# Masked attention, layer normalisation and a routed feed-forward over eight batches

A Trainium2 kernel in raw Bass, and a series of changes to it. Each change is traced through the code, then its result is given.

The kernel runs five engine queues under hand-written semaphores: a prologue, mainly for batch 0, then a body for each of eight batches, each with four head groups of four steps. Operands are split into a high and a low float32r part. For each group TensorE first computes logits whose row maxima VectorE reduces, and the transposed maxima return through DRAM into `qa`, so that ScalarE's exponentials of the second logits are shifted. `probs` feeds the accumulation in `pv_bank`, and the result goes through `pv_sb` and VectorE to normalisation and the feed-forward. TensorE shares `bankA` and `bankB` among projections, transposes and feed-forward products; each `take` names the semaphore count that frees the bank again.

## The inputs

The reference program's inputs, by name, type and shape:

~~~text
x: float32 [8, 256, 512]
ctx_2048: float32 [8, 256, 512]
mask_Bx1x2048_fk1: float32 [8, 1, 512]
g_xattn: float32 [1]
g_ffn: float32 [1]
L0_xattn_Wq: float32 [256, 256]
L0_xattn_bq: float32 [256]
L0_xattn_Wk: float32 [256, 256]
L0_xattn_bk: float32 [256]
L0_xattn_Wv: float32 [256, 256]
L0_xattn_bv: float32 [256]
L0_ffn_Wr: float32 [32, 512]
L0_ffn_U: float32 [32, 512, 16]
L0_ffn_V: float32 [32, 16, 512]
L0_ffn_attr: float32 [32, 32]
L0_ffn_Wa: float32 [1, 32]
~~~

## The kernel

This version passes the check below. Parts that the changes do not touch are left out, as marked.

~~~python
import concourse.bass as bass
from concourse import mybir
from contextlib import ExitStack
F32 = mybir.dt.float32
F32R = mybir.dt.float32r
ALU = mybir.AluOpType
ACT = mybir.ActivationFunctionType
AX_X = mybir.AxisListType.X
B, C, T = 8, 256, 512
D = 16
HG = 4
NG = 4
NT = T // 128
NC = C // 128
UNITS = HG * NT
E_, R = 32, 16
WU_COLS = E_ + E_ * R
FHALF = WU_COLS // 2
S0 = (FHALF - E_) // R
NEG = -1000000.0
EPS = 1e-5
LOAD_DMAS = 6
SENT = -3.0e38
PICK = 3.0e38
def build(nc, x, ctx_, mask, mask_cols, g_x, g_f, wqT, wkT, wvT, bq, bk, bv, wu, v2, attr, wa, out):
    with ExitStack() as st_:
        def sb(name, shape, dt=F32):
            return st_.enter_context(nc.sbuf_tensor(name, shape, dt))
        def sem(name):
            return st_.enter_context(nc.semaphore(name))
        def scratch(name, shape):
            return nc.dram_tensor(name, shape, F32, kind="Internal").ap()
# ... lines 33 to 124 left out
        def bank(name):
            return st_.enter_context(nc.psum_tensor(name, [128, 512], F32))
# ... lines 127 to 181 left out
        def wait(eng, s, value):
            if isinstance(value, int) and value <= 0:
                return
            eng.wait_ge(s, value)
        idle = {}
        def wait_apart(eng, place, *waits):
            for s, value in waits:
                wait(eng, s, value)
            eng.memset(carrier[0:1, place:place + 1], 0.0)
        def low_part(eng, lo, full, hi, done):
            eng.tensor_tensor(lo, full, hi.bitcast(F32), ALU.subtract).then_inc(done, 1)
        def before(b, g):
            return (b, g - 1) if g else (b - 1, NG - 1)
        def ahead(b, g):
            return (b, g + 2) if g < 2 else (b + 1, g - 2)
        MAX_BANKS = [v % 3 for v in range(NG * UNITS - 1)] + [1]
        def max_bank_of(g, u):
            return max_bank[MAX_BANKS[g * UNITS + u]]
        def max_bank_age(g, u):
            v = g * UNITS + u
            return next(n for n in range(1, NG * UNITS) if MAX_BANKS[v - n] == MAX_BANKS[v])
        MAX_SHARE = ((1, 1, 1, 1, 2), (1, 1, 1, 1, 0), (1, 1, 1, 1, 1), (1, 1, 1, 1, 1),
                     (1, 1, 1, 1, 0), (1, 1, 1, 1, 1), (0, 1, 0, 0, 0), (1, 0, 0, 1, 0))
        EARLY = 8
        FIRST_SHARE = ((2, 2, 2, 2, 0), (1, 1, 1, 1, 0), (1, 1, 1, 1, 1), (1, 1, 1, 1, 1),
                       (2, 1, 1, 1, 1), (1, 1, 1, 1, 0), (1, 1, 1, 1, 0), (1, 1, 1, 1, 0))
        assert sum(map(sum, MAX_SHARE)) == 2 * UNITS
        assert sum(map(sum, FIRST_SHARE)) == 3 * UNITS - EARLY
        def max_share(b, g, s, i, first):
            opening = first and g < 2
            places = [n for step in (FIRST_SHARE if opening else MAX_SHARE) for n in step]
# ... lines 213 to 217 left out
        def batches(eng, body, peeled=1):
            for b in range(peeled):
                body(b, b == 0, False, True)
            with eng.Fori(peeled, B - 2) as b:
                body(b, False, False, True)
            body(B - 2, False, False, False)
            body(B - 1, False, True, False)
        block = st_.enter_context(nc.Block())
        @block.sync
        def _(sp):
# ... lines 228 to 236 left out
            def load_mask(b):
                wait(sp, q_masked, b * 2)
                wait(sp, k_masked, b * 2)
                row = mask[bass.ds(b, 1)].rearrange("b o t -> (b o t)").partition_broadcast(128)
                sp.dma_start(mask_bc[:], row).then_inc(mask_loaded, 16)
            def load_xres(h):
                wait(sp, xp_done, h)
                sp.dma_start(x_res[:], x[bass.ds(h * 128, 128), :]).then_inc(xres_loaded, 16)
            def store_k(b, ct):
                wait(sp, k_split, b * 2 + (ct + 1))
                rows = k_parts[bass.ds((b * NC + ct) * 384, 384), :].rearrange("(r p) t -> p r t", p=128)
                twice = k_hi[:].bitcast(F32).unsqueeze(1).to_broadcast([128, 2, T])
                sp.dma_start(rows[:, 0::2], twice).then_inc(k_stored, 16)
                sp.dma_start(rows[:, 1], k_lo[:].bitcast(F32)).then_inc(k_stored, 16)
            def store_q(b, ct):
                wait(sp, q_split, b * 2 + (ct + 1))
                rows = q_parts[bass.ds((b * NC + ct) * 256, 256), :].rearrange("(r p) t -> p r t", p=128)
                sp.dma_start(rows[:, 0], q_hi[:].bitcast(F32)).then_inc(q_stored, 16)
                sp.dma_start(rows[:, 1], q_lo[:].bitcast(F32)).then_inc(q_stored, 16)
            def load_slot_side(b, g, side, src, parts, starts, mask_rows, stored):
                wait(sp, exp_logits, (b * NG + (g + 1 - NG)) * UNITS)
                if isinstance(b, int) and b == 0:
                    wait(sp, zeroed_v, g + 1)
                    wait(sp, zeroed_p, g + 1)
                rows = mask_rows[bass.ds(b * 4, 4), :].unsqueeze(1).to_broadcast([4, HG, T])
                sp.dma_start(side[64:68, g].bitcast(F32), rows).then_inc(slot_loaded[g], 16)
                wait(sp, stored, b * 64 + (g // 2 + 1) * 32)
                rows = src[bass.ds((b * NC + g // 2) * (parts * 128), parts * 128), :]\
                    .rearrange("(k h) t -> k h t", h=8)
# ... lines 266 to 273 left out
            def load_slot(b, g):
                load_slot_k(b, g)
                load_slot_q(b, g)
            def max_to_rows(b, g):
                G = b * NG + g
                wait(sp, max_T_copied, G + 1)
                rows = max_rows[bass.ds(G * 32, 32), :]
                sp.dma_start(rows, neg_max_T[:].bitcast(F32)).then_inc(max_stored, 16)
                wait(sp, max_stored, (G + 1) * 16)
                sp.dma_start(qa[96:98, g].bitcast(F32),
                             rows.rearrange("(h j tt) t -> h j (tt t)", h=2, j=HG)).then_inc(max_loaded[g], 16)
            def store_y(h):
                wait(sp, y_done, h + 1)
                sp.dma_start(out[bass.ds(h * 128, 128), :], y[:]).then_inc(y_stored, 16)
# ... lines 288 to 320 left out
            wait(sp, wk_split, 1)
            wait(sp, wv_split, 1)
            for k in range(NT):
                sp.dma_start(v2_sb[k], v2[k * 128:(k + 1) * 128, :]).then_inc(v2_loaded, 16)
            load_x(1)
            load_ctx(1)
            store_k(0, 1)
            store_q(0, 1)
            load_slot(0, 2)
            load_slot(0, 3)
            load_mask(1)
            max_to_rows(0, 0)
            wait(sp, v2_split, NT)
            def body(b, first, last, inputs_left):
                if not first:
                    load_slot(b, 3)
                if inputs_left:
                    load_ctx(b + 2)
                if not first:
                    load_xres(b * 2 - 1)
                    store_y(b * 2 - 2)
                max_to_rows(b, 1)
                if not last:
                    store_k(b + 1, 0)
                    store_q(b + 1, 0)
                    load_slot(b + 1, 0)
                max_to_rows(b, 2)
                if inputs_left:
                    load_x(b + 2)
                if not last:
                    load_slot(b + 1, 1)
                load_xres(b * 2)
                if not first:
                    store_y(b * 2 - 1)
                max_to_rows(b, 3)
                if not last:
                    store_k(b + 1, 1)
                    store_q(b + 1, 1)
                    load_slot(b + 1, 2)
                    max_to_rows(b + 1, 0)
                if inputs_left:
                    load_mask(b + 2)
            batches(sp, body)
            load_xres(B * 2 - 1)
            store_y(B * 2 - 2)
            store_y(B * 2 - 1)
            sp.wait_ge(y_stored, B * NC * 16)
        @block.gpsimd
        def _(pool):
            idle[pool] = pool.alloc_register("pool_idle")
            pool.reg_mov(idle[pool], 0)
            for g in (0, 1):
                pool.memset(qa[64:96, g].bitcast(F32), 0.0).then_inc(zeroed_p, 1)
            pool.wait_ge(zeroed_p, 2)
            pool.memset(minus_half[:], -0.5).then_inc(ident_ready, 1)
            pool.memset(minus_one[:], -1.0).then_inc(ident_ready, 1)
            pool.memset(eps_sb[:], EPS).then_inc(ident_ready, 1)
            pool.memset(ones[:], 1.0).then_inc(ident_ready, 1)
            pool.memset(ident[:], 0.0).then_inc(ident_ready, 1)
            pool.wait_ge(ident_ready, 5)
            pool.affine_select(out=ident[:], in_=ident[:], compare_op=ALU.not_equal, fill=1.0, base=0,
                               pattern=[[-1, 128]], channel_multiplier=1).then_inc(ident_ready, 1)
            def ln_x(b):
                wait(pool, mv_done, b * 2 + 2)
                wait(pool, xn_done, b * 2)
                pool.tensor_tensor(var_eps[:], mv[:, :, 1], eps_sb[:], ALU.add).then_inc(ln_step, 1)
                pool.tensor_tensor(neg_mean[:], mv[:, :, 0], minus_one[:], ALU.mult).then_inc(ln_step, 1)
                pool.wait_ge(ln_step, b * 4 + 2)
                pool.tensor_tensor(rstd[:], var_eps[:], minus_half[:], ALU.pow).then_inc(ln_step, 1)
                pool.wait_ge(ln_step, b * 4 + 3)
                pool.tensor_tensor(shift[:], neg_mean[:], rstd[:], ALU.mult).then_inc(ln_step, 1)
            def ln_xp(h):
                wait(pool, mv2_done, h + 1)
                wait(pool, h_done, h)
                pool.tensor_tensor(var_eps2[:], mv2[:, 1:2], eps_sb[:, 0:1], ALU.add).then_inc(ln2_step, 1)
                pool.tensor_tensor(neg_mean2[:], mv2[:, 0:1], minus_one[:, 0:1], ALU.mult).then_inc(ln2_step, 1)
                pool.wait_ge(ln2_step, h * 4 + 2)
                pool.tensor_tensor(rstd2[:], var_eps2[:], minus_half[:, 0:1], ALU.pow).then_inc(ln2_step, 1)
                pool.wait_ge(ln2_step, h * 4 + 3)
                pool.tensor_tensor(shift2[:], neg_mean2[:], rstd2[:], ALU.mult).then_inc(ln2_step, 1)
            def split_xn(b):
                wait(pool, q_proj, b * 2)
                for ct in range(NC):
                    pool.wait_ge(xn_hi_done, b * 2 + (ct + 1))
                    low_part(pool, xn_lo[:, ct], x_sb[:, ct], xn_hi[:, ct], xn_split)
            def split_ctx(b):
                for c in range(NC):
                    pool.wait_ge(ctx_hi_done, b * 2 + (c + 1))
                    low_part(pool, ctx_lo[:, c], ctx_sb[:, c], ctx_hi[:, c], ctx_split)
            def mask_q(b, ct):
                pool.wait_ge(q_biased, b * 2 + (ct + 1))
                pool.wait_ge(mask_loaded, b * 16 + 16)
                pool.tensor_tensor(qf[:], qf[:], mask_bc[:], ALU.mult).then_inc(q_masked, 1)
            def mask_k(b, ct):
                pool.wait_ge(k_biased, b * 2 + (ct + 1))
                pool.wait_ge(mask_loaded, b * 16 + 16)
                pool.tensor_tensor(kf[:], kf[:], mask_bc[:], ALU.mult).then_inc(k_masked, 1)
            def split_q(b, ct):
                pool.wait_ge(q_hi_done, b * 2 + (ct + 1))
                low_part(pool, q_lo[:], qf[:], q_hi[:], q_split)
            def split_k(b, ct):
                pool.wait_ge(k_hi_done, b * 2 + (ct + 1))
                low_part(pool, k_lo[:], kf[:], k_hi[:], k_split)
            def mask_columns(b):
                wait(pool, v_ready, b * NG)
                pool.tensor_tensor(carrier[0:1, 7:8], minus_half[0:1, 0:1], minus_half[0:1, 0:1], ALU.mult)
                pool.tensor_tensor(sm_cols[:], mcols[:, bass.ds(b * NT, NT)], ones[:], ALU.mult).then_inc(sm_ready, 1)
            def place_v(b, g):
                pool.wait_ge(v_biased_done, b * 2 + 2)
                if g == 0:
                    pool.wait_ge(sm_ready, b + 1)
                wait(pool, pv_step, (b * NG + (g + 1 - NG)) * NT)
                src = v_biased[:, :, g * HG * D:(g + 1) * HG * D].rearrange("p s (j d) -> p s j d", j=HG)
                sm = sm_cols[:].unsqueeze(2).unsqueeze(3).to_broadcast([128, NT, HG, D])
                pool.tensor_tensor(v_ext[:, g, :, :, 0:D], src, sm, ALU.mult).then_inc(v_ready, 1)
            ln_x(0)
            pool.wait_ge(wq_hi_done, 1)
            low_part(pool, wq_lo[:], wq_sb, wq_hi[:], wq_split)
            split_xn(0)
            mask_k(0, 0)
            split_k(0, 0)
            pool.wait_ge(wv_hi_done, 1)
            low_part(pool, wv_lo[:], wv_sb, wv_hi[:], wv_split)
            pool.wait_ge(wv_split, 1)
            for g in (2, 3):
                pool.memset(qa[64:96, g].bitcast(F32), 0.0).then_inc(zeroed_p, 1)
            pool.wait_ge(zeroed_p, NG)
            mask_k(0, 1)
            split_k(0, 1)
            mask_q(0, 1)
            split_q(0, 1)
            pool.memset(v_ext[:, :, :, :, D + 1:32], 0.0).then_inc(padded, 1)
            pool.memset(v_ext[:, :, :, :, D:D + 1], 1.0).then_inc(padded, 1)
            pool.wait_ge(small_consts, 80)
            mask_columns(0)
            for g in range(NG - 1):
                place_v(0, g)
            for k in range(NT):
                pool.wait_ge(v2_hi_done, k + 1)
                low_part(pool, v2_lo[:, k], v2_sb[k], v2_hi[:, k], v2_split)
            split_ctx(1)
            ln_x(1)
            def body(b, first, last, inputs_left):
                place_v(b, NG - 1)
                if not last:
                    mask_k(b + 1, 0)
                    split_xn(b + 1)
                    split_k(b + 1, 0)
                    mask_q(b + 1, 0)
                if not first:
                    ln_xp(b * 2 - 1)
                if not last:
                    split_q(b + 1, 0)
                    mask_columns(b + 1)
                    place_v(b + 1, 0)
                    place_v(b + 1, 1)
                    mask_k(b + 1, 1)
                    split_k(b + 1, 1)
                    mask_q(b + 1, 1)
                ln_xp(b * 2)
                if not last:
                    split_q(b + 1, 1)
                if inputs_left:
                    ln_x(b + 2)
                    split_ctx(b + 2)
                if not last:
                    place_v(b + 1, 2)
# ... lines 488 to 490 left out
        def _(act):
            def exp_unit(b, g, s, j):
                S = (b * NG + g) * NT + s
                if j == 0:
                    wait(act, pv_step, S - 1)
                act.wait_ge(exp_logits, S * HG + (j + 1))
                act.activation(probs[:, s % 2, j], exp_bank[j % 2][:], ACT.Exp).then_inc(exp_done, 1)
            def copy_max_T(b, g):
                G = b * NG + g
                act.wait_ge(max_T, G + 1)
                wait(act, max_stored, G * 16)
                act.activation(neg_max_T[:], bankB[0:2 * UNITS, 0:128], ACT.Copy).then_inc(max_T_copied, 1)
            def copy_pv(b, g):
                G = b * NG + g
                act.wait_ge(pv_step, G * NT + NT)
                wait(act, pv_T, G)
                act.activation(pv_sb[:], pv_bank[:], ACT.Copy).then_inc(pv_copied, 1)
            def normalise_x(b, ct):
                act.wait_ge(ln_step, b * 4 + 4)
                act.activation(x_sb[:, ct], x_sb[:, ct], ACT.Identity,
                               bias=shift[:, ct:ct + 1], scale=rstd[:, ct:ct + 1]).then_inc(xn_done, 1)
            def high_xn(b, ct):
                act.wait_ge(xn_done, b * 2 + (ct + 1))
                wait(act, q_proj, b * 2)
                act.activation(xn_hi[:, ct], x_sb[:, ct], ACT.Copy).then_inc(xn_hi_done, 1)
            def high_ctx(b, c):
                act.wait_ge(ctx_loaded, b * 16 + 16)
                wait(act, k_proj, b * 2)
                wait(act, v_proj, b * 2)
                act.activation(ctx_hi[:, c], ctx_sb[:, c], ACT.Copy).then_inc(ctx_hi_done, 1)
            def bias_q(b, ct):
                act.wait_ge(q_proj, b * 2 + (ct + 1))
                wait(act, q_stored, (b * 2 + ct) * 32)
                act.activation(qf[:], bankB[:], ACT.Identity, bias=bq_sb[:, ct:ct + 1], scale=0.25)\
                   .then_inc(q_biased, 1)
            def bias_k(b, ct, bank=bankB):
                act.wait_ge(k_proj, b * 2 + (ct + 1))
                wait(act, k_stored, (b * 2 + ct) * 32)
                act.activation(kf[:], bank[:], ACT.Identity, bias=bk_sb[:, ct:ct + 1])\
                   .then_inc(k_biased, 1)
            def high_q(b, ct):
                act.wait_ge(q_masked, b * 2 + (ct + 1))
                act.activation(q_hi[:], qf[:], ACT.Copy).then_inc(q_hi_done, 1)
            def high_k(b, ct):
                act.wait_ge(k_masked, b * 2 + (ct + 1))
                act.activation(k_hi[:], kf[:], ACT.Copy).then_inc(k_hi_done, 1)
            def normalise_xp(h):
                act.wait_ge(ln2_step, h * 4 + 4)
                wait(act, h_T, h)
                act.activation(h_sb[:], xp[:], ACT.Identity, bias=shift2[:], scale=rstd2[:]).then_inc(h_done, 1)
            def high_hT(h):
                act.wait_ge(h_T, h + 1)
                wait(act, ffn_in, h * 2)
                act.activation(hT_hi[:], bankA[:], ACT.Copy).then_inc(hT_hi_done, 1)
            def exp_scores(h):
                act.wait_ge(neg_top_done, h + 1)
                act.activation(escore[:], scores[:, 0:E_], ACT.Exp, bias=neg_top[:], accum_out=esum[:])\
                   .then_inc(escore_done, 1)
            def high_zT(h):
                act.wait_ge(z_T, h + 1)
                wait(act, ffn_out, h)
                act.activation(zT_hi[:], bankA[:], ACT.Copy).then_inc(zT_hi_done, 1)
            def high_weights(loaded, value, full, hi, done):
                act.wait_ge(loaded, value)
                act.activation(hi, full, ACT.Copy).then_inc(done, 1)
            high_ctx(0, 0)
            high_ctx(0, 1)
# ... lines 558 to 566 left out
            act.wait_ge(bq_scaled, 1)
            bias_q(0, 0)
            high_q(0, 0)
            act.wait_ge(small_consts, 80)
            act.activation(tanh_g[:], gates[:], ACT.Tanh).then_inc(tanh_done, 1)
            high_weights(wu_loaded, 16, wu_sb, wu_hi[:], wu_hi_done)
            act.wait_ge(aw_step, 2)
            act.activation(aw_th[:], aw_lin[:], ACT.Tanh, scale=0.5).then_inc(tanh_done, 1)
            bias_k(0, 1, bankA)
            bias_q(0, 1)
            high_k(0, 1)
            high_q(0, 1)
            for k in range(NT):
                high_weights(v2_loaded, 16 * NT, v2_sb[k], v2_hi[:, k], v2_hi_done)
            high_ctx(1, 0)
            high_ctx(1, 1)
            copy_max_T(0, 0)
            def body(b, first, last, inputs_left):
                for g in range(NG):
                    late, half = b * 2 - 2 + g // 2, b * 2 - 1 + g // 2
                    even, ffn = g % 2 == 0, g >= 2 or not first
                    for s in range(NT):
                        for j in range(HG):
                            exp_unit(b, g, s, j)
                            if even:
                                if s == (2 if first and g == 0 else 0) and j == 2:
                                    copy_max_T(b, g + 1)
                                if s == 0 and j == 2 and not first:
                                    high_zT(late)
                                if s == 0 and j == 3 and (g or not first):
                                    copy_pv(*before(b, g))
                                if s == 0 and j < 2 and g == 0 and not last:
                                    normalise_x(b + 1, j)
                                if s == 1 and j in (1, 3) and g == 0 and not last:
                                    high_xn(b + 1, j // 2)
                                if s == 1 and j == 0 and not last:
                                    bias_k(b + 1, g // 2)
                                if s == 2 and j == 1 and not last:
                                    high_k(b + 1, g // 2)
                                if s == 3 and j == 0 and not last:
                                    bias_q(b + 1, g // 2)
                            else:
                                if s == 0 and j == 0 and not last:
                                    high_q(b + 1, g // 2)
                                if s == 0 and j == 1 and ffn:
                                    normalise_xp(half)
                                if s < 2 and j == 2 and g == 3 and inputs_left:
                                    high_ctx(b + 2, s)
                                if s == 0 and j == 3:
                                    copy_pv(*before(b, g))
                                if s == 1 and j == 0 and ffn:
                                    high_hT(half)
                                if s == (2 if first and g == 1 else 1) and j == 1 and (g == 1 or not last):
                                    copy_max_T(*((b, 2) if g == 1 else (b + 1, 0)))
                                if s == 2 and j == 0 and ffn:
                                    exp_scores(half)
                                if s == 3 and j == 2 and g == 3 and last:
                                    high_zT(half)
            batches(act, body, peeled=2)
            copy_pv(B - 1, NG - 1)
            normalise_xp(B * 2 - 1)
            high_hT(B * 2 - 1)
            exp_scores(B * 2 - 1)
            high_zT(B * 2 - 1)
        @block.vector
        def _(dve):
            idle[dve] = dve.alloc_register("dve_idle")
            dve.reg_mov(idle[dve], 0)
            def x_stats(b, ct):
                if ct == 0:
                    dve.wait_ge(x_loaded, b * 16 + 16)
                    wait(dve, xn_done, b * 2)
                dve.bn_stats(stats[:, ct], x_sb[:, ct]).then_inc(stats_done, 1)
            def x_mean_var(b):
                for ct in range(NC):
                    wait_apart(dve, ct, (stats_done, b * 2 + (ct + 1)))
                    dve.bn_aggr(mv[:, ct], stats[:, ct]).then_inc(mv_done, 1)
            def bias_v(b, i):
                dve.wait_ge(v_proj, b * 2 + (i + 1))
                wait(dve, v_ready, b * NG)
                dve.tensor_tensor(v_biased[:, 2 * i:2 * i + 2], (bankA, bankB)[i][:].rearrange("p (s c) -> p s c", s=2),
                                  bv_sb[:].unsqueeze(1).to_broadcast([128, 2, C]), ALU.add)\
                   .then_inc(v_biased_done, 1)
            def max_unit(b, g, u):
                U = (b * NG + g) * UNITS + u
                dve.wait_ge(max_logits, U + 1)
                if u == 0:
                    wait(dve, max_parts, b * NG + g - 1)
                dve.tensor_reduce(neg_max[:, g % 2, u:u + 1], max_bank_of(g, u)[:], AX_X, ALU.max, negate=True)\
                   .then_inc(max_done, 1)
            def split_max(b, g):
                G = b * NG + g
# ... lines 659 to 664 left out
            def norm_attn(b, g):
                G = b * NG + g
# ... lines 667 to 671 left out
                tm = tm_gate[:, bass.ds(b * NT, NT)].unsqueeze(2).to_broadcast([128, NT, HG])
                dve.tensor_tensor(rscale[:], rsum[:], tm, ALU.mult).then_inc(norm_step, 1)
                dve.wait_ge(norm_step, G * 2 + 2)
                if g % 2 == 0:
# ... lines 676 to 698 left out
            ROUTER_STEPS = 10
# ... lines 700 to 751 left out
            def add_ffn(h):
                dve.wait_ge(ffn_out, h + 1)
                wait(dve, y_stored, h * 16)
                dve.tensor_tensor(y[:], bankA[:], xp[:], ALU.add).then_inc(y_done, 1)
            dve.memset(ka[64:98, 0].bitcast(F32), 1.0).then_inc(zeroed_v, 1)
            for ct in range(NC):
                x_stats(0, ct)
# ... lines 759 to 764 left out
            dve.wait_ge(q_consts, 32)
            dve.tensor_scalar(bq_sb[:], bq_sb[:], 0.25, None, ALU.mult).then_inc(bq_scaled, 1)
            dve.wait_ge(mask_all_loaded, 16)
            dve.tensor_scalar(m8q, m8, NEG, None, ALU.mult).then_inc(mask_step, 1)
            dve.tensor_scalar(m8k, m8, -1.0, 1.0, ALU.mult, ALU.add).then_inc(mask_step, 1)
            dve.wait_ge(mask_step, 2)
            dve.tensor_copy(m8q_hi, m8q).then_inc(mask_step, 1)
            dve.tensor_copy(m8k_hi, m8k).then_inc(mask_step, 1)
            dve.wait_ge(mask_step, 4)
            dve.tensor_tensor(m8q_lo, m8q, m8q_hi.bitcast(F32), ALU.subtract).then_inc(mask_step, 1)
            dve.tensor_tensor(m8k_lo, m8k, m8k_hi.bitcast(F32), ALU.subtract).then_inc(mask_step, 1)
            dve.memset(ka[64:98, 1].bitcast(F32), 1.0).then_inc(zeroed_v, 1)
            dve.wait_ge(q_biased, 1)
            dve.wait_ge(mask_loaded, 16)
            dve.tensor_tensor(qf[:], qf[:], mask_bc[:], ALU.mult).then_inc(q_masked, 1)
            dve.wait_ge(q_hi_done, 1)
            low_part(dve, q_lo[:], qf[:], q_hi[:], q_split)
            dve.memset(scores[:], SENT)
            dve.memset(top2[:], SENT)
            dve.wait_ge(small_consts, 80)
            by_expert = "p (s a) -> p s a"
            dve.tensor_tensor(attr_wa.rearrange(by_expert, s=E_), attr_sb.rearrange(by_expert, s=E_),
                              wa_sb[:].unsqueeze(1).to_broadcast([128, E_, E_]), ALU.mult).then_inc(aw_step, 1)
            dve.wait_ge(aw_step, 1)
            dve.tensor_reduce(aw_lin[:], attr_wa.rearrange(by_expert, s=E_), AX_X, ALU.add).then_inc(aw_step, 1)
            dve.wait_ge(wu_hi_done, 1)
            low_part(dve, wu_lo[:], wu_sb, wu_hi[:], wu_split)
            for g in (2, 3):
                dve.memset(ka[64:98, g].bitcast(F32), 1.0).then_inc(zeroed_v, 1)
            dve.wait_ge(tanh_done, 2)
            dve.tensor_scalar(aw[:], aw_th[:], 0.5, 0.5, ALU.mult, ALU.add).then_inc(aw_step, 1)
            dve.tensor_scalar(tm_gate[:], mcols[:], tanh_g[:, 0:1], None, ALU.mult).then_inc(tm_gate_done, 1)
            for u in range(UNITS):
                max_unit(0, 0, u)
                if u == 8:
                    bias_v(0, 0)
                if u == 11:
                    bias_v(0, 1)
            split_max(0, 0)
            for u in range(EARLY):
                max_unit(0, 1, u)
            for ct in range(NC):
                x_stats(1, ct)
            x_mean_var(1)
            def body(b, first, last, inputs_left):
                for g in range(NG):
                    late, half = b * 2 - 2 + g // 2, b * 2 - 1 + g // 2
                    even, ffn = g % 2 == 0, g >= 2 or not first
                    for s in range(NT):
                        for i in range(5):
                            if not (last and g >= 2):
                                for mb, mg, u in max_share(b, g, s, i, first):
                                    max_unit(mb, mg, u)
                                    if u == UNITS - 1:
                                        split_max(mb, mg)
                            if i == 4:
                                continue
                            if even:
                                if s == 0 and i == 0 and ffn:
                                    norm_attn(*before(*before(b, g)))
                                if s == 0 and i == 3 and not first:
                                    split_zT(late)
                                if s == 1 and i == 1 and not first:
                                    add_ffn(late)
                                if s == 2 and i == 0 and ffn:
                                    norm_attn(*before(b, g))
                                if s == 3 and ffn:
                                    if i == 0:
                                        add_attn(half)
                                    if i == 1:
                                        xp_stats(half)
                                    if i == 2:
                                        xp_mean_var(half)
                            else:
                                if s == 0 and i in (0, 2) and g == 1 and not last:
                                    bias_v(b + 1, i // 2)
                                if s == 0 and i in (1, 3) and g == 3 and inputs_left:
                                    x_stats(b + 2, i // 2)
                                if s == 1 and i == 0 and g == 3 and inputs_left:
                                    x_mean_var(b + 2)
                                if s == 1 and i == 1 and ffn:
                                    split_hT(half)
                                if s == 1 and i == 3 and ffn:
                                    pick(half, 0)
                                    pick(half, 1)
                                if s == 2 and i == 0 and ffn:
                                    pick(half, 2)
                                if s == 2 and i == 2 and ffn:
                                    weigh(half, 0)
                                if s == 2 and i == 3 and ffn:
                                    weigh(half, 1)
                                    weigh(half, 2)
                                if s == 3 and i == 0 and ffn:
                                    weigh(half, 3)
                                if s == 3 and i == 3 and g == 3 and last:
                                    split_zT(half)
# ... lines 861 to 876 left out
        def _(pe):
# ... lines 878 to 881 left out
            def product(dst, lhs, rhs, done):
# ... lines 883 to 887 left out
                if done is not None:
                    mm.then_inc(done, 1)
            def tiles(parts, count, cols=slice(None)):
                return [[t[:, c, cols] for c in range(count)] for t in parts]
            def column_tiles(parts):
# ... lines 893 to 903 left out
            def project_v(b, i):
                take("AB"[i], v_biased_done, b * 2 + (i + 1))
                for s in range(2):
                    rows = slice((2 * i + s) * 128, (2 * i + s + 1) * 128)
                    product((bankA, bankB)[i][:, s * C:(s + 1) * C], tiles((ctx_hi, ctx_lo), NC, rows),
                            tiles((wv_hi, wv_lo), NC), v_proj if s else None)
            def max_unit(b, g, u):
                if u == 0:
                    pe.wait_ge(slot_loaded[g], b * (16 * LOAD_DMAS) + 16 * LOAD_DMAS)
                wait(pe, max_done, (b * NG + g) * UNITS + (u + 1 - max_bank_age(g, u)))
                j, tt = divmod(u, NT)
                pe.matmul(max_bank_of(g, u)[:], qa[0:96, g, j, tt * 128:(tt + 1) * 128], ka[0:96, g, j],
                          start=True, stop=True).then_inc(max_logits, 1)
            def exp_unit(b, g, s, j):
                if s == 0 and j == 0:
                    pe.wait_ge(max_loaded[g], b * 16 + 16)
                U = (b * NG + g) * UNITS + (s * HG + j)
                wait(pe, exp_done, U - 1)
                pe.matmul(exp_bank[j % 2][:], ka[0:98, g, j, s * 128:(s + 1) * 128], qa[0:98, g, j],
                          start=True, stop=True).then_inc(exp_logits, 1)
            def pv_half(b, g, s, half):
                G = b * NG + g
                if half == 0:
                    pe.wait_ge(exp_done, (G * NT + s + 1) * HG)
                    if s == 0:
                        pe.wait_ge(v_ready, G + 1)
                        wait(pe, pv_copied, G)
                cols = slice(half * (T // 2), (half + 1) * (T // 2))
                for j in range(HG):
                    mm = pe.matmul(pv_bank[32 * j:32 * j + 32, cols], v_ext[:, g, s, j], probs[:, s % 2, j, cols],
                                   start=(s == 0 and half == 0), stop=(s == NT - 1), skip_group_check=True)
                if half == 1:
                    mm.then_inc(pv_step, 1)
            def transpose_max(b, g):
                G = b * NG + g
                pe.wait_ge(max_parts, G + 1)
                take("B", max_T_copied, G + 1)
                pe.transpose(bankB[0:2 * UNITS, 0:128], neg_max_parts[:].bitcast(F32), ident[:]).then_inc(max_T, 1)
            def transpose4(dst, tiles, done):
                for k in range(NT):
                    mm = pe.transpose(dst[:, k * 128:(k + 1) * 128], tiles(k), ident[:])
                mm.then_inc(done, 1)
            def transpose_pv(b, g):
                G = b * NG + g
                pe.wait_ge(pv_copied, G + 1)
                take("BA"[g % 2], attn_normed, G + 1)
                transpose4((bankB, bankA)[g % 2], lambda k: pv_sb[:, k * 128:(k + 1) * 128], pv_T)
            def transpose_attn(h):
                pe.wait_ge(attn_normed, h * 2 + 2)
                take("A", xp_done, h + 1)
                transpose4(bankA, lambda k: attn_T[:, k], attn_back)
# ... lines 955 to 958 left out
            def ffn_first(h, n):
                if n == 0:
                    pe.wait_ge(hT_split, h + 1)
                take("AB"[n], z_done, h * 2 + n + 1)
                product((bankA, bankB)[n][:, 0:FHALF], column_tiles((hT_hi, hT_lo)),
                        tiles((wu_hi, wu_lo), NT, slice(n * FHALF, (n + 1) * FHALF)), ffn_in)
            def transpose_z(h):
                pe.wait_ge(z_done, h * 2 + 2)
                take("A", zT_split, h + 1)
                transpose4(bankA, lambda k: z[:, k * 128:(k + 1) * 128], z_T)
            def ffn_second(h):
                pe.wait_ge(zT_split, h + 1)
                take("A", y_done, h + 1)
                product(bankA[:], column_tiles((zT_hi, zT_lo)), tiles((v2_hi, v2_lo), NT), ffn_out)
            pe.wait_ge(wk_split, 1)
            project_k(0, 0, "A")
            pe.wait_ge(wq_split, 1)
            project_q(0, 0)
            project_k(0, 1, "A")
            project_q(0, 1)
            for u in range(UNITS):
                max_unit(0, 0, u)
                if u == 6:
                    pe.wait_ge(wv_split, 1)
                    project_v(0, 0)
                if u == 9:
                    project_v(0, 1)
            pe.wait_ge(ident_ready, 6)
            for u in range(EARLY):
                if u == 2:
                    transpose_max(0, 0)
                max_unit(0, 1, u)
            pe.wait_ge(padded, 2)
            pe.wait_ge(wu_split, 1)
            def body(b, first, last, inputs_left):
                if not first:
                    released["A"] = (z_done, b * 4 - 3)
                    released["B"] = (attn_normed, b * 4 - 1)
                for g in range(NG):
                    late, half = b * 2 - 2 + g // 2, b * 2 - 1 + g // 2
                    even, ffn = g % 2 == 0, g >= 2 or not first
                    if first and g == 1:
                        pe.wait_ge(v2_split, NT)
                    for s in range(NT):
                        def max_units(i):
                            if not (last and g >= 2):
                                for unit in max_share(b, g, s, i, first):
                                    max_unit(*unit)
                        for i in range(4):
                            max_units(i)
                            exp_unit(b, g, s, i)
                            if i % 2 and (s or g or not first):
                                pb, pg = (b, g) if s else before(b, g)
                                pv_half(pb, pg, (s - 1) % NT, i // 2)
                            if even and s == 0 and i == 1 and not first:
                                transpose_z(late)
                            if even and s == (2 if first and g == 0 else 0) and i == 2:
                                transpose_max(b, g + 1)
                            if not even and s == 1 and i == 2 and ffn:
                                ffn_first(half, 0)
                            if s == 3 and i == 1 and g == 3 and last:
                                transpose_z(half)
                        if even:
                            if s == 0 and not last:
                                project_k(b + 1, g // 2)
                            if s == 1 and ffn:
                                transpose_pv(*before(b, g))
                            if s == 2 and ffn:
                                transpose_attn(half)
                            if s == 3 and g == 0 and not last:
                                project_v(b + 1, 0)
                        elif ffn and s == 0:
                            transpose_h(half)
                        max_units(4)
                        if even:
                            if s == 0 and not first:
                                ffn_second(late)
                            if s == 2 and not last:
                                project_q(b + 1, g // 2)
                            if s == 3 and g == 0 and not last:
                                project_v(b + 1, 1)
                        else:
                            if s == (1 if first and g == 1 else 0) and (g == 1 or not last):
                                transpose_max(*((b, 2) if g == 1 else (b + 1, 0)))
                            if s == 1 and ffn:
                                ffn_first(half, 1)
                            if s == 3:
                                transpose_pv(*before(b, g))
                            if s == 3 and g == 3 and last:
                                ffn_second(half)
            batches(pe, body)
            for half in range(2):
                pv_half(B - 1, NG - 1, NT - 1, half)
            transpose_pv(B - 1, NG - 1)
            h = B * 2 - 1
            transpose_attn(h)
            transpose_h(h)
            ffn_first(h, 0)
            ffn_first(h, 1)
            transpose_z(h)
            ffn_second(h)
def kernel(**inputs):
# ... lines 1061 to 1064 left out
    def column_tiles(v):
        return v.reshape(-1, 128).T
# ... lines 1067 to 1088 left out
    for name, v in named.items():
        v = np.ascontiguousarray(v)
        arrays["in_" + name] = v
        aps.append(nc.dram_tensor("in_" + name, v.shape, mybir.dt.from_np(v.dtype), kind="ExternalInput").ap())
    out = nc.dram_tensor("out_0", (B * C, T), F32, kind="ExternalOutput").ap()
# ... lines 1094 to 1097 left out
~~~

## The check

Each version is built for the chip and then run in the instruction-level simulator with its race detector on. The run must end, and the outputs must be finite and agree with the reference within bounds. A version can fail by a data race (a PSUM bank conflict among them), a semaphore race, a deadlock, NaN or inf, wrong values, a read of memory that it has not written, or a refusal by the build. The simulator fills memory that was never written with NaN and refuses most reads of bytes that still belong to an earlier tile.

## Change 1, to the kernel above

~~~diff
--- before.py
+++ after.py
@@ -200,8 +200,8 @@
         def max_bank_age(g, u):
             v = g * UNITS + u
             return next(n for n in range(1, NG * UNITS) if MAX_BANKS[v - n] == MAX_BANKS[v])
-        MAX_SHARE = ((1, 1, 1, 1, 2), (1, 1, 1, 1, 0), (1, 1, 1, 1, 1), (1, 1, 1, 1, 1),
-                     (1, 1, 1, 1, 0), (1, 1, 1, 1, 1), (0, 1, 0, 0, 0), (1, 0, 0, 1, 0))
+        MAX_SHARE = ((0, 1, 1, 2, 3), (1, 1, 2, 1, 0), (1, 1, 1, 0, 1), (1, 1, 0, 1, 1),
+                     (0, 1, 1, 1, 0), (1, 1, 1, 1, 1), (0, 1, 0, 1, 0), (1, 0, 0, 1, 0))
         EARLY = 8
         FIRST_SHARE = ((2, 2, 2, 2, 0), (1, 1, 1, 1, 0), (1, 1, 1, 1, 1), (1, 1, 1, 1, 1),
                        (2, 1, 1, 1, 1), (1, 1, 1, 1, 0), (1, 1, 1, 1, 0), (1, 1, 1, 1, 0))
@@ -589,7 +589,7 @@
                         for j in range(HG):
                             exp_unit(b, g, s, j)
                             if even:
-                                if s == (2 if first and g == 0 else 0) and j == 2:
+                                if s == (2 if first and g == 0 else 0) and j == 1:
                                     copy_max_T(b, g + 1)
                                 if s == 0 and j == 2 and not first:
                                     high_zT(late)
@@ -921,19 +921,16 @@
                 wait(pe, exp_done, U - 1)
                 pe.matmul(exp_bank[j % 2][:], ka[0:98, g, j, s * 128:(s + 1) * 128], qa[0:98, g, j],
                           start=True, stop=True).then_inc(exp_logits, 1)
-            def pv_half(b, g, s, half):
+            def probs_v(b, g, s):
                 G = b * NG + g
-                if half == 0:
-                    pe.wait_ge(exp_done, (G * NT + s + 1) * HG)
-                    if s == 0:
-                        pe.wait_ge(v_ready, G + 1)
-                        wait(pe, pv_copied, G)
-                cols = slice(half * (T // 2), (half + 1) * (T // 2))
+                pe.wait_ge(exp_done, (G * NT + s + 1) * HG)
+                if s == 0:
+                    pe.wait_ge(v_ready, G + 1)
+                    wait(pe, pv_copied, G)
                 for j in range(HG):
-                    mm = pe.matmul(pv_bank[32 * j:32 * j + 32, cols], v_ext[:, g, s, j], probs[:, s % 2, j, cols],
-                                   start=(s == 0 and half == 0), stop=(s == NT - 1), skip_group_check=True)
-                if half == 1:
-                    mm.then_inc(pv_step, 1)
+                    mm = pe.matmul(pv_bank[32 * j:32 * j + 32], v_ext[:, g, s, j], probs[:, s % 2, j],
+                                   start=(s == 0), stop=(s == NT - 1), skip_group_check=True)
+                mm.then_inc(pv_step, 1)
             def transpose_max(b, g):
                 G = b * NG + g
                 pe.wait_ge(max_parts, G + 1)
@@ -1006,14 +1003,14 @@
                                     max_unit(*unit)
                         for i in range(4):
                             max_units(i)
+                            if even and s == (2 if first and g == 0 else 0) and i == 2:
+                                transpose_max(b, g + 1)
                             exp_unit(b, g, s, i)
-                            if i % 2 and (s or g or not first):
+                            if i == 1 and (s or g or not first):
                                 pb, pg = (b, g) if s else before(b, g)
-                                pv_half(pb, pg, (s - 1) % NT, i // 2)
+                                probs_v(pb, pg, (s - 1) % NT)
                             if even and s == 0 and i == 1 and not first:
                                 transpose_z(late)
-                            if even and s == (2 if first and g == 0 else 0) and i == 2:
-                                transpose_max(b, g + 1)
                             if not even and s == 1 and i == 2 and ffn:
                                 ffn_first(half, 0)
                             if s == 3 and i == 1 and g == 3 and last:
@@ -1047,8 +1044,7 @@
                             if s == 3 and g == 3 and last:
                                 ffn_second(half)
             batches(pe, body)
-            for half in range(2):
-                pv_half(B - 1, NG - 1, NT - 1, half)
+            probs_v(B - 1, NG - 1, NT - 1)
             transpose_pv(B - 1, NG - 1)
             h = B * 2 - 1
             transpose_attn(h)
~~~

The change merges the two `pv_half` calls into one full-width `probs_v`, redistributes `MAX_SHARE`, and moves `transpose_max` and `copy_max_T` slightly earlier on even groups. Two things are to be checked: whether `copy_max_T` after `j == 1` can always receive `max_T` without a circular wait through `bankB`, and whether `start=(s == 0)` and `pv_step` still initialise and guard `pv_bank` and `probs`.

On even groups TensorE issues `exp_unit` 0 and 1, then `transpose_max(b, g + 1)`, then unit 2. ScalarE stops for `max_T` after `j == 1`, having needed only units 0 and 1. The maxima of `(b, g + 1)` end in an earlier step: the new rows still total 20 and 12. `bankB` was last taken by an even group's `transpose_pv`, which `norm_attn` frees at `s == 0 and i == 0`. In the very first group it was taken by `project_k(1, 0)`, which `bias_k(1, 0)` frees at `s == 1`. Neither waits for this copy. `max_stored` ≥ `G * 16` already held when `max_loaded` released the group's first unit.

Each `probs_v` matmul writes one 32-partition quadrant over 512 columns, a whole bank. `start=(s == 0)` clears the written-bits of that bank and quadrant, so step 0 overwrites and steps 1 to 3 add. `pv_copied` ≥ G guards the restart.

`pv_step` still rises once per step, on the fourth matmul, and the Trainium skill's TensorE page has matmuls end in program order. The `exp_done` count that `probs_v` waits for, 4S, is one `exp_unit` 1 has already met. `probs` stays guarded by `pv_step` ≥ S - 1.

Verdict: it passes the check.

Result: the version passed the check.

## Change 2, to the kernel above

~~~diff
--- before.py
+++ after.py
@@ -329,8 +329,8 @@
             load_slot(0, 2)
             load_slot(0, 3)
             load_mask(1)
+            wait(sp, v2_split, NT)
             max_to_rows(0, 0)
-            wait(sp, v2_split, NT)
             def body(b, first, last, inputs_left):
                 if not first:
                     load_slot(b, 3)
@@ -361,8 +361,8 @@
                 if inputs_left:
                     load_mask(b + 2)
             batches(sp, body)
+            store_y(B * 2 - 2)
             load_xres(B * 2 - 1)
-            store_y(B * 2 - 2)
             store_y(B * 2 - 1)
             sp.wait_ge(y_stored, B * NC * 16)
         @block.gpsimd
@@ -437,11 +437,11 @@
             pool.wait_ge(wq_hi_done, 1)
             low_part(pool, wq_lo[:], wq_sb, wq_hi[:], wq_split)
             split_xn(0)
-            mask_k(0, 0)
-            split_k(0, 0)
             pool.wait_ge(wv_hi_done, 1)
             low_part(pool, wv_lo[:], wv_sb, wv_hi[:], wv_split)
-            pool.wait_ge(wv_split, 1)
+            mask_q(0, 0)
+            split_q(0, 0)
+            pool.wait_ge(q_split, 1)
             for g in (2, 3):
                 pool.memset(qa[64:96, g].bitcast(F32), 0.0).then_inc(zeroed_p, 1)
             pool.wait_ge(zeroed_p, NG)
~~~

The change moves the `v2_split` wait ahead of `max_to_rows(0, 0)`, swaps the closing `store_y` and `load_xres`, and replaces GpSimd's opening `mask_k`/`split_k` with `mask_q`/`split_q`. Two things are to be checked: whether the first `qf` and `kf` tiles are each masked and split exactly once, and whether `v2_split` can reach `NT` before `max_to_rows(0, 0)` has run.

VectorE's prologue still waits for `q_biased` 1, multiplies `qf` by `mask_bc` and splits it. GpSimd now calls `mask_q(0, 0)` and `split_q(0, 0)` as well, so `qf` has two maskers, and `kf`'s first tile has none. `k_masked` first rises in `mask_k(0, 1)`, which waits for `k_biased` 2. `bias_k(0, 1)` gives that count, but it waits for `k_stored` 32. Every `store_k` waits for `k_split` of at least 1, and the first `split_k` left is `split_k(0, 1)`, behind `mask_k(0, 1)`. The circle is closed with `k_masked` at 0.

From `act.wait_ge(bq_scaled, 1)` on, ScalarE's prologue is printed whole and holds no `high_k(0, 0)`, so that call stands ahead of `bias_q(0, 0)`. It waits for `k_masked` 1, and ScalarE's queue is strict FIFO. `q_biased` stays 0, both masks of `qf` hold, and their unordered double write never begins.

`v2_split` depends on `v2_loaded`, `high_weights` and GpSimd's `low_part`, none of which waits for `max_to_rows(0, 0)`. That wait adds no circle of its own; the run ends in the `k_masked` deadlock.

Verdict: it deadlocks.

Result: the version deadlocked.

~~~text
DeadlockException: Deadlock detected!
simulate(): machine quiescent with 32 timeline(s) still parked — deadlock:
  core 0 I-1011: parked on SemWait { wait: SyncWait { sync_type: semaphore, id: 192, ant_name: Some("k_masked"), wait_mode: sem_ge_imm, wait_value: Some(1), wait_reg: None }, receive_overhead_ns: 8 }
  core 0 I-1013: parked on DeviceAcquire { device: Engine { engine: Activation, component: WAIT_STAGE }, role: OTHER, parts: DeviceParts { mask: 65535, mode: 0 } }
  core 0 I-2455: parked on SemWait { wait: SyncWait { sync_type: semaphore, id: 165, ant_name: Some("q_biased"), wait_mode: sem_ge_imm, wait_value: Some(1), wait_reg: None }, receive_overhead_ns: 11 }
  core 0 I-4244: parked on DeviceAcquire { device: Engine { engine: PE, component: WAIT_STAGE }, role: OTHER, parts: DeviceParts { mask: 65535, mode: 0 } }
[cut]
~~~

## Change 3, on top of change 1

~~~diff
--- before.py
+++ after.py
@@ -202,8 +202,8 @@
             return next(n for n in range(1, NG * UNITS) if MAX_BANKS[v - n] == MAX_BANKS[v])
         MAX_SHARE = ((0, 1, 1, 2, 3), (1, 1, 2, 1, 0), (1, 1, 1, 0, 1), (1, 1, 0, 1, 1),
                      (0, 1, 1, 1, 0), (1, 1, 1, 1, 1), (0, 1, 0, 1, 0), (1, 0, 0, 1, 0))
-        EARLY = 8
-        FIRST_SHARE = ((2, 2, 2, 2, 0), (1, 1, 1, 1, 0), (1, 1, 1, 1, 1), (1, 1, 1, 1, 1),
+        EARLY = 6
+        FIRST_SHARE = ((2, 2, 2, 2, 2), (1, 1, 1, 1, 0), (1, 1, 1, 1, 1), (1, 1, 1, 1, 1),
                        (2, 1, 1, 1, 1), (1, 1, 1, 1, 0), (1, 1, 1, 1, 0), (1, 1, 1, 1, 0))
         assert sum(map(sum, MAX_SHARE)) == 2 * UNITS
         assert sum(map(sum, FIRST_SHARE)) == 3 * UNITS - EARLY
@@ -256,7 +256,7 @@
             def load_slot_side(b, g, side, src, parts, starts, mask_rows, stored):
                 wait(sp, exp_logits, (b * NG + (g + 1 - NG)) * UNITS)
                 if isinstance(b, int) and b == 0:
-                    wait(sp, zeroed_v, g + 1)
+                    wait(sp, zeroed_v, (1, 2, 4, 4)[g])
                     wait(sp, zeroed_p, g + 1)
                 rows = mask_rows[bass.ds(b * 4, 4), :].unsqueeze(1).to_broadcast([4, HG, T])
                 sp.dma_start(side[64:68, g].bitcast(F32), rows).then_inc(slot_loaded[g], 16)
@@ -327,9 +327,9 @@
             store_k(0, 1)
             store_q(0, 1)
             load_slot(0, 2)
+            max_to_rows(0, 0)
             load_slot(0, 3)
             load_mask(1)
-            max_to_rows(0, 0)
             wait(sp, v2_split, NT)
             def body(b, first, last, inputs_left):
                 if not first:
@@ -453,13 +453,13 @@
             pool.memset(v_ext[:, :, :, :, D:D + 1], 1.0).then_inc(padded, 1)
             pool.wait_ge(small_consts, 80)
             mask_columns(0)
-            for g in range(NG - 1):
-                place_v(0, g)
             for k in range(NT):
                 pool.wait_ge(v2_hi_done, k + 1)
                 low_part(pool, v2_lo[:, k], v2_sb[k], v2_hi[:, k], v2_split)
+            for g in range(NG - 1):
+                place_v(0, g)
+            ln_x(1)
             split_ctx(1)
-            ln_x(1)
             def body(b, first, last, inputs_left):
                 place_v(b, NG - 1)
                 if not last:
@@ -570,6 +570,8 @@
             act.wait_ge(small_consts, 80)
             act.activation(tanh_g[:], gates[:], ACT.Tanh).then_inc(tanh_done, 1)
             high_weights(wu_loaded, 16, wu_sb, wu_hi[:], wu_hi_done)
+            act.wait_ge(zeroed_v, 3)
+            act.activation(ka[64:98, 3], ka[64:98, 2].bitcast(F32), ACT.Copy).then_inc(zeroed_v, 1)
             act.wait_ge(aw_step, 2)
             act.activation(aw_th[:], aw_lin[:], ACT.Tanh, scale=0.5).then_inc(tanh_done, 1)
             bias_k(0, 1, bankA)
@@ -578,9 +580,9 @@
             high_q(0, 1)
             for k in range(NT):
                 high_weights(v2_loaded, 16 * NT, v2_sb[k], v2_hi[:, k], v2_hi_done)
+            copy_max_T(0, 0)
             high_ctx(1, 0)
             high_ctx(1, 1)
-            copy_max_T(0, 0)
             def body(b, first, last, inputs_left):
                 for g in range(NG):
                     late, half = b * 2 - 2 + g // 2, b * 2 - 1 + g // 2
@@ -595,7 +597,7 @@
                                     high_zT(late)
                                 if s == 0 and j == 3 and (g or not first):
                                     copy_pv(*before(b, g))
-                                if s == 0 and j < 2 and g == 0 and not last:
+                                if s == (1 if first else 0) and j < 2 and g == 0 and not last:
                                     normalise_x(b + 1, j)
                                 if s == 1 and j in (1, 3) and g == 0 and not last:
                                     high_xn(b + 1, j // 2)
@@ -773,7 +775,8 @@
             dve.wait_ge(mask_step, 4)
             dve.tensor_tensor(m8q_lo, m8q, m8q_hi.bitcast(F32), ALU.subtract).then_inc(mask_step, 1)
             dve.tensor_tensor(m8k_lo, m8k, m8k_hi.bitcast(F32), ALU.subtract).then_inc(mask_step, 1)
-            dve.memset(ka[64:98, 1].bitcast(F32), 1.0).then_inc(zeroed_v, 1)
+            for g in (1, 2):
+                dve.memset(ka[64:98, g].bitcast(F32), 1.0).then_inc(zeroed_v, 1)
             dve.wait_ge(q_biased, 1)
             dve.wait_ge(mask_loaded, 16)
             dve.tensor_tensor(qf[:], qf[:], mask_bc[:], ALU.mult).then_inc(q_masked, 1)
@@ -787,22 +790,21 @@
                               wa_sb[:].unsqueeze(1).to_broadcast([128, E_, E_]), ALU.mult).then_inc(aw_step, 1)
             dve.wait_ge(aw_step, 1)
             dve.tensor_reduce(aw_lin[:], attr_wa.rearrange(by_expert, s=E_), AX_X, ALU.add).then_inc(aw_step, 1)
-            dve.wait_ge(wu_hi_done, 1)
-            low_part(dve, wu_lo[:], wu_sb, wu_hi[:], wu_split)
-            for g in (2, 3):
-                dve.memset(ka[64:98, g].bitcast(F32), 1.0).then_inc(zeroed_v, 1)
             dve.wait_ge(tanh_done, 2)
             dve.tensor_scalar(aw[:], aw_th[:], 0.5, 0.5, ALU.mult, ALU.add).then_inc(aw_step, 1)
             dve.tensor_scalar(tm_gate[:], mcols[:], tanh_g[:, 0:1], None, ALU.mult).then_inc(tm_gate_done, 1)
             for u in range(UNITS):
                 max_unit(0, 0, u)
-                if u == 8:
-                    bias_v(0, 0)
-                if u == 11:
-                    bias_v(0, 1)
             split_max(0, 0)
             for u in range(EARLY):
                 max_unit(0, 1, u)
+                if u == 2:
+                    bias_v(0, 0)
+                if u == 4:
+                    bias_v(0, 1)
+                if u == 0:
+                    dve.wait_ge(wu_hi_done, 1)
+                    low_part(dve, wu_lo[:], wu_sb, wu_hi[:], wu_split)
             for ct in range(NC):
                 x_stats(1, ct)
             x_mean_var(1)
@@ -975,16 +977,16 @@
             project_q(0, 1)
             for u in range(UNITS):
                 max_unit(0, 0, u)
-                if u == 6:
+            pe.wait_ge(ident_ready, 6)
+            for u in range(EARLY):
+                max_unit(0, 1, u)
+                if u == 0:
                     pe.wait_ge(wv_split, 1)
                     project_v(0, 0)
-                if u == 9:
+                if u == 1:
+                    transpose_max(0, 0)
+                if u == 3:
                     project_v(0, 1)
-            pe.wait_ge(ident_ready, 6)
-            for u in range(EARLY):
-                if u == 2:
-                    transpose_max(0, 0)
-                max_unit(0, 1, u)
             pe.wait_ge(padded, 2)
             pe.wait_ge(wu_split, 1)
             def body(b, first, last, inputs_left):
~~~

The change reorders the prologue on all engines, lowers `EARLY` to 6, fills `ka[64:98, 3]` by a ScalarE copy, and delays the first `normalise_x`. Two things are to be checked: whether `zeroed_v` orders every fill of `ka` before the slot loads that overwrite it, and whether `transpose_max(0, 0)`, `copy_max_T`, `project_v(0, 1)` and `bias_v(0, 1)` hand over `bankB` without a circular wait.

VectorE's memsets of `ka[64:98, g]` for slots 0, 1 and 2 bring `zeroed_v` to 1, 2 and 3 in queue order. ScalarE waits for 3, copies slot 2 into slot 3 and makes the count 4. The loads wait for `(1, 2, 4, 4)[g]`: slots 0 and 1 for their own memset, slot 2 for the copy that reads it, slot 3 for the copy that fills it. Every fill and every read of a fill is ordered before the overwriting load.

TensorE issues `max_unit(0, 1, 0)`, `project_v(0, 0)`, unit 1, `transpose_max(0, 0)`, units 2 and 3, then `project_v(0, 1)`. VectorE's `split_max(0, 0)` precedes all its `(0, 1)` units, and unit 3 needs only `max_done` 17, the first of them. `bankB` is held for `max_T_copied` 1. ScalarE's `copy_max_T(0, 0)` now precedes `high_ctx(1, 0)`, whose `v_proj` 2 is `project_v(0, 1)`'s own increment, so the copy does not wait for the projection.

VectorE reaches `bias_v(0, 1)` after unit 4. TensorE issues unit 4 on `max_done` 18, which VectorE has given by unit 1. `bias_v(0, 0)` needs only the earlier `project_v(0, 0)`.

Verdict: it passes the check.

Result: the version passed the check.
